# A change to a kernel

A Trainium2 kernel in Tile for eight cores. Each change is traced through the code before it is run; then its result is given, and at the end why.

## The inputs

From the reference program:

~~~python
kernel_name = 'mk_seq_postln_d2_jaxref_r8_9cd775'
~~~

The reference program's inputs, by name, type and shape, before any split over the cores:

~~~text
L0_attn_x: bfloat16 [1, 2048, 128]
L0_attn_Q_w: bfloat16 [16, 128, 64]
L0_attn_Q_b: bfloat16 [16, 64]
L0_attn_K_w: bfloat16 [16, 128, 64]
L0_attn_K_b: bfloat16 [16, 64]
L0_attn_V_w: bfloat16 [16, 128, 64]
L0_attn_V_b: bfloat16 [16, 64]
L0_attn_O_w: bfloat16 [16, 64, 128]
L0_attn_O_b: bfloat16 [128]
L0_ffn_w1_w: bfloat16 [512, 128]
L0_ffn_w1_s: bfloat16 [512]
L0_ffn_w2_w: bfloat16 [512, 128]
L0_ffn_w2_s: bfloat16 [512]
L0_ffn_h1_w: bfloat16 [512, 512]
L0_ffn_h1_s: bfloat16 [512]
L0_ffn_h2_w: bfloat16 [512, 512]
L0_ffn_h2_s: bfloat16 [512]
L0_ffn_w3_w: bfloat16 [128, 512]
L0_ffn_w3_s: bfloat16 [128]
L1_attn_wq: bfloat16 [128, 128]
L1_attn_bq: bfloat16 [128]
L1_attn_wk: bfloat16 [128, 128]
L1_attn_bk: bfloat16 [128]
L1_attn_wv: bfloat16 [128, 128]
L1_attn_bv: bfloat16 [128]
L1_attn_wo: bfloat16 [128, 128]
L1_attn_bo: bfloat16 [128]
L1_attn_wfq: bfloat16 [128, 128]
L1_attn_bfq: bfloat16 [128]
L1_attn_wfg: bfloat16 [128, 128]
L1_attn_bfg: bfloat16 [128]
L1_attn_up: bfloat16 [16, 1, 8]
L1_attn_uz: bfloat16 [16, 1, 8]
L1_ffn_W: bfloat16 [128, 128]
L1_ffn_b: bfloat16 [128]
L1_ffn_lora_down: bfloat16 [4, 100]
L1_ffn_lora_up: bfloat16 [50, 4]
L1_ffn_down_aux: bfloat16 [100, 128]
L1_ffn_up_aux: bfloat16 [128, 50]
~~~

## The kernel

This version passes the check below. Parts that the changes do not touch are left out, as marked.

~~~python
import ml_dtypes
import numpy as np
import concourse.bass as bass
from concourse import mybir
DT = mybir.dt
ACT = mybir.ActivationFunctionType
ALU = mybir.AluOpType
AX = mybir.AxisListType
F32, BF, F16, F32R, I32 = DT.float32, DT.bfloat16, DT.float16, DT.float32r, DT.int32
ET = mybir.EngineType
NLE = "natural_log_exp_and_others"
EPS = 1e-5
NCB = 128 + 128 + 256 + 128 + 16
def input_shard_spec():
    return {}
def _consts():
    p = np.arange(128)
    ident = np.eye(128, dtype=np.float32)
    step = (np.arange(128)[None, :] - p[:, None] >= 0).astype(np.float32)
    half = np.zeros((128, 2, 128), np.float32)
    half[:, 0, :64] = 1
    half[:, 1, 64:] = 1
    cen = ident - 1.0 / 128
    blk = (p[:, None] // 8 == np.arange(16)[None, :]).astype(np.float32)
    cb = np.concatenate([ident, step, half.reshape(128, 256), cen, blk], axis=1)
    j = (8 * np.arange(256)[None, :] + np.arange(8)[:, None]).reshape(-1)
    jc = j - 1024
    jl = jc & 7
    jh = jc - jl
    sq = jc.astype(np.int64) ** 2
    s2 = (sq >> 12) << 12
    s1 = ((sq >> 4) & 255) << 4
    s0 = sq & 15
    one = np.ones_like(jc)
    jf = np.stack([-s2, -s1, -s0, jh, jl, -one] * 3 + [one]).astype(np.float32)
    sel = np.zeros((19, 4, 32), np.float32)
    for i in range(18):
        sel[i, :, 8 + i] = 1
    sel = np.repeat(sel.reshape(19, 1, 128), 4, axis=1).reshape(19, 512)
    rid = (8 * (128 * np.arange(2)[None, None, :] + p[None, :, None]) + np.arange(8)[:, None, None]).astype(np.float32)
    b16 = lambda a: np.ascontiguousarray(a).astype(ml_dtypes.bfloat16)
    return b16(cb), b16(jf), b16(sel), np.ascontiguousarray(rid)
def kernel(tc, ins, outs):
    nc = tc.nc
    groups = [list(range(8))]
    cb_d, jf_d, sel_d, rid_d = (
        nc.inline_tensor(a, name=n) for a, n in zip(_consts(), ("c_big", "c_jf", "c_sel", "c_rid"))
    )
    x_d = ins["L0_attn_x"][0]
    out_d = outs[0][0]
    wp = tc.alloc_tile_pool(name="w", bufs=1)
    PSUM = bass.MemoryType.PSUM
    psS = tc.alloc_tile_pool(name="psS", bufs=2, space=PSUM)
    psX = tc.alloc_tile_pool(name="psX", bufs=1, space=PSUM)
    psM = [tc.alloc_tile_pool(name=f"psM{i}", bufs=1, space=PSUM) for i in range(2)]
    sp0 = tc.alloc_tile_pool(name="l0s", bufs=1)
    def T(shape, dt, name, pool=None, **kw):
        return (pool or wp).tile(list(shape), dt, name=name, **kw)
    V, S, G, P, Y = nc.vector, nc.scalar, nc.gpsimd, nc.tensor, nc.sync
    MM = lambda o, l, r, st=True, sp=True: P.matmul(o, l, r, start=st, stop=sp)
    def slot():
        return psS.tile([128, 2, 512], F32, name="st")
    def slotx():
        return psX.tile([128, 2, 512], F32, name="px")
    cnt = [0]
    def bank(dt=F32, i=None):
        if i is None:
            i = cnt[0] % 2
            cnt[0] += 1
        return psM[i].tile([128, 512 if dt == F32 else 1024], dt, name=f"bank{i}", tag=f"bank{i}")
# ... lines 71 to 73 left out
    cb = T([128, NCB], BF, "cb")
# ... lines 75 to 78 left out
    ow = T([128, 8, 128], BF, "ow", sp0)
    xT = T([128, 1, 2048], BF, "xT")
    xk = T([128, 16, 128], BF, "xk")
    NB = 22
# ... lines 83 to 87 left out
    S.dma_start(out=cb[:, 0:128], in_=cb_d[:, 0:128])
# ... lines 89 to 92 left out
    S.dma_start(out=kw[:, 0:4], in_=hv("L0_attn_K_w")[:, 0:4])
    Y.dma_start(out=qw[:, 0:4], in_=hv("L0_attn_Q_w")[:, 0:4])
    S.dma_start(out=brow[0:8], in_=r2("L0_attn_Q_b"))
    Y.dma_start_transpose(out=xT[:], in_=x_d)
    Y.dma_start(out=cb[:, 128:NCB], in_=cb_d[:, 128:NCB])
    Y.dma_start(out=xk[:], in_=xkv)
    Y.dma_start(out=kw[:, 4:16], in_=hv("L0_attn_K_w")[:, 4:16])
    Y.dma_start(out=qw[:, 4:16], in_=hv("L0_attn_Q_w")[:, 4:16])
    Y.dma_start(out=vw[:], in_=hv("L0_attn_V_w"))
    Y.dma_start(out=ow[:], in_=ins["L0_attn_O_w"].rearrange("(g a) d m -> (a d) g m", a=2))
    Y.dma_start(out=brow[8:16], in_=r2("L0_attn_V_b"))
    for i, n in enumerate(("bq", "bv", "bfq", "bfg")):
        Y.dma_start(out=brow[16 + i : 17 + i], in_=rowv("L1_attn_" + n))
    for i, n in enumerate(("up", "uz")):
        Y.dma_start(out=brow[20 + i : 21 + i], in_=ins["L1_attn_" + n].rearrange("h o d -> o (h d)"))
    r1 = T([1, 4, 128], BF, "r1")
    for i, n in enumerate(("L1_attn_bq", "L1_attn_bo", "L1_ffn_b", "L0_attn_O_b")):
        Y.dma_start(out=r1[:, i], in_=rowv(n))
# ... lines 111 to 114 left out
    w3t = T([128, 4, 128], BF, "w3t", sp0)
    sb = T([128, 4, 512], BF, "sb", sp0)
    sb3 = T([128, 128], BF, "sb3", sp0)
    for i, n in enumerate(("w1", "w2", "h1", "h2")):
        Y.dma_start(out=sb[:, i], in_=ins[f"L0_ffn_{n}_s"][None, :].broadcast_to([128, 512]))
    Y.dma_start(out=sb3[:], in_=ins["L0_ffn_w3_s"][None, :].broadcast_to([128, 128]))
    wqt = T([128, 1, 128], BF, "wqt", sp0)
    for n, t in (("w1", w1t), ("w2", w2t), ("h1", h1t), ("h2", h2t), ("w3", w3t)):
        Y.dma_start_transpose(out=t[:], in_=ins[f"L0_ffn_{n}_w"][:, :])
    Y.dma_start_transpose(out=wqt[:], in_=ins["L1_attn_wq"][:, :])
    wl = T([128, 7, 128], BF, "wl")
    for i, n in enumerate(("attn_wq", "attn_wk", "attn_wv", "attn_wfq", "attn_wfg", "ffn_W", "attn_wo")):
        Y.dma_start(out=wl[:, i], in_=ins["L1_" + n][:, :])
    wop = T([128, 4, 128], BF, "wop", sp0)
    G.memset(wop[:].bitcast(F32), 0.0)
    wov = ins["L1_attn_wo"].rearrange("(g a d) m -> a d g m", a=4, d=8)
    for a in range(4):
        Y.dma_start(out=wop[32 * a : 32 * a + 8], in_=wov[a])
    jf = T([19, 2048], BF, "jf")
    sel = T([19, 4, 4, 32], BF, "sel")
    Y.dma_start(out=jf[:], in_=jf_d[:, :])
    Y.dma_start(out=sel[:], in_=sel_d[:, :].rearrange("i (g a d) -> i g a d", g=4, a=4))
    Y.dma_start(
        out=sel[18:19, :, :, 0:8], in_=ins["L1_attn_bk"].rearrange("(o g a d) -> o g a d", o=1, g=4, a=4)
    )
    dax = T([100, 128], BF, "dax", sp0)
    uax = T([128, 50], BF, "uax", sp0)
    ldn = T([4, 100], BF, "ldn", sp0)
    lup = T([50, 4], BF, "lup", sp0)
    Y.dma_start(out=dax[:], in_=ins["L1_ffn_down_aux"][:, :])
    Y.dma_start(out=uax[:], in_=ins["L1_ffn_up_aux"][:, :])
    Y.dma_start(out=ldn[:], in_=ins["L1_ffn_lora_down"][:, :])
    Y.dma_start(out=lup[:], in_=ins["L1_ffn_lora_up"][:, :])
    rid = T([128, 2], F32, "rid")
    Y.dma_start(out=rid[:], in_=rid_d[bass.ds(pid_s, 1)].rearrange("e p b -> (e p) b"))
    ident = cb[:, 0:128]
    half = cb[:, 256:512].rearrange("p (h c) -> p h c", h=2)
    cen = cb[:, 512:640]
    blk = cb[:, 640:656]
# ... lines 154 to 160 left out
    wkT = T([128, 8, 128], F32R, "wkT")
    def wk_transposes(lo, hi, eng):
        t = bank(BF)
        for g in range(lo, hi):
            P.transpose(t[:, 128 * (g - lo) : 128 * (g - lo) + 128], kw[:, 2 * g : 2 * g + 2].rearrange("p a d -> p (a d)"), ident)
        src = t[:, 0 : 128 * (hi - lo)].rearrange("p (g m) -> p g m", g=hi - lo)
        if eng is S:
            S.copy(wkT[:, lo:hi], src)
        else:
            V.tensor_copy(wkT[:, lo:hi], src)
# ... lines 171 to 177 left out
    def q_group(g):
        t = bank()
        for k in range(2):
            MM(t[:, 256 * k : 256 * k + 256], qw[:, 4 * g + 2 * k : 4 * g + 2 * k + 2].rearrange("p a d -> p (a d)"), xoT[:])
        for k in range(2):
            S.activation(
                qT[:, 2 * g + k], t[:, 256 * k : 256 * k + 256], ACT.Identity, bias=qb8[:, 2 * g + k : 2 * g + k + 1], scale=0.125
            )
    def y_group(g, par):
        t = bank()
        r = slice(64 * par, 64 * par + 64)
        for k in range(2):
            MM(t[:, 256 * k : 256 * k + 256], wkT[r, 2 * g + k], qT[r, 2 * g + k])
        V.tensor_copy(Yt[:, g, par::2], t[:].rearrange("p (k q) -> p k q", k=2))
    q_group(0)
    y_group(0, 0)
    y_group(0, 1)
    mask = T([128, 16], BF, "mask", sp0)
    V.tensor_copy(
        mask[:], cb[:, bass.ds(pid_v + 128, 128)].rearrange("p (t e) -> p t e", e=8)[:, :, 0]
    )
    ones_b = T([128, 256], BF, "ones_b", sp0)
# ... lines 200 to 209 left out
    G.memset(okl[:], 0.0)
    ok1 = T([128, 256], F32, "ok1")
    G.memset(ok1[:], 1.0)
    pairs = [(0,), (4, 12), (7, 9), (1, 15), (2, 14), (3, 13), (5, 11), (6, 10), (8,)]
    tiles = [(g, pr) for g in range(4) for pr in pairs]
    NT = len(tiles)
    stile, ptile, px, acc = {}, {}, {}, {}
    ABASE = (0, 256, 448, 560)
    AW = (256, 192, 112, 64)
    fresh = (0, 4, 9, 12)
    def segs(pr):
        off, res = 0, []
        for k in pr:
            n = 256 - 16 * k
            res.append((k, off, n))
            off += 2 * n
        return res, off
    def qk(i):
        g, pr = tiles[i]
        st = slot()
        stile[i] = st
        for k, off, n in segs(pr)[0]:
            for b in range(2):
                MM(
                    st[:, b, off : off + 2 * n].rearrange("p (h n) -> p h n", h=2),
                    xT[:, 0, 128 * k : 128 * k + 128],
                    Yt[:, g, 2 * b : 2 * b + 2, 16 * k : 256],
                )
    def ex(i):
        g, pr = tiles[i]
        sg, w = segs(pr)
        pt = sp0.tile([128, 2, 512], BF, name="pt", bufs=4)
        ptile[i] = pt
        S.activation(pt[:, :, 0:w], stile.pop(i)[:, :, 0:w], ACT.Exp)
        if g not in acc:
            acc[g] = sp0.tile([128, 4, 624], BF, name="acc", bufs=2)
        A = acc[g]
        for (k, off, n), e in zip(sg, (V, G)):
            v = pt[:, :, off : off + 2 * n].rearrange("p b (h n) -> p b h n", h=2)
            e.tensor_tensor(
                v[:, :, :, 0:16],
                v[:, :, :, 0:16],
                mask[:, None, None, :].broadcast_to([128, 2, 2, 16]),
                ALU.mult,
            )
        for k, off, n in sg:
            if k == 8:
                continue
            v = pt[:, :, off : off + 2 * n].rearrange("p b (h n) -> p b h n", h=2)
            jj = 2 if k == 9 else k // 4
            base = ABASE[jj] + AW[jj] - n
            av = A[:, :, base : base + n].rearrange("p (b h) n -> p b h n", b=2)
            if k in fresh:
                V.tensor_copy(av, v)
            else:
                V.tensor_tensor(av, av, v, ALU.add)
    lastpt = {}
    def av(i):
        g, pr = tiles[i]
        if g not in px:
            px[g] = slotx()
        pt = ptile.pop(i)
        if pr == (8,):
            lastpt[g] = pt
        for k, off, n in segs(pr)[0]:
            for b in range(2):
                MM(
                    px[g][:, b].rearrange("p (h n) -> p h n", h=2)[:, :, 16 * k : 256],
                    xk[:, k],
                    pt[:, b, off : off + 2 * n].rearrange("p (h n) -> p h n", h=2),
                    st=(k == 0),
                    sp=(k == 8),
                )
    pxs, rl, lnl = {}, {}, {}
    ctxT = T([128, 8, 256], F32R, "ctxT")
    def px_evac(g, engs):
        pxs[g] = sp0.tile([128, 4, 256], F32R, name="pxs", bufs=2)
        v = pxs[g][:].rearrange("p (b h) n -> p b (h n)", b=2)
        for b, e in enumerate(engs):
            (e.tensor_copy if e is V else e.copy)(v[:, b], px[g][:, b])
    def merge(g):
        A = acc[g]
        for jj in (2, 1, 0):
            o, o2, w2 = ABASE[jj], ABASE[jj + 1], AW[jj + 1]
            lo = o + AW[jj] - w2
            V.tensor_tensor(A[:, :, lo : lo + w2], A[:, :, lo : lo + w2], A[:, :, o2 : o2 + w2], ALU.add)
    def l_phase(g):
        A = acc[g]
        t = bank()
        tv = t[:].rearrange("p (k n) -> p k n", k=2)
        pv = lastpt[g][:, :, 0:256].rearrange("p b (h n) -> p b h n", h=2)
        for par in range(2):
            MM(tv, half[:, par], A[:, par::2, 0:256], st=(par == 0), sp=False)
        for par in range(2):
            MM(tv[:, :, 128:256], half[:, par], pv[:, :, par], st=False, sp=(par == 1))
        ln = lnl[g] = wp.tile([128, 512], F32, name="lnl", bufs=2)
        S.activation(ln[:], t[:], ACT.Ln)
        rl[g] = sp0.tile([128, 512], F32, name="rl", bufs=2)
        S.activation(rl[g][:], ln[:], ACT.Exp, scale=-1.0)
    def ln_check(g):
        tmp = wp.tile([128, 512], F32, name="lsq", bufs=1)
        G.tensor_tensor(tmp[:], lnl[g][:], lnl[g][:], ALU.mult)
        G.tensor_tensor(okl[:], okl[:], tmp[:], ALU.add)
    def ctx_phase(g, split=False):
        t = bank()
        for k in range(2):
            for par in range(2):
                MM(t[:, 256 * k : 256 * k + 256], vwp[:, 4 * g + 2 * k + par], pxs[g][:, 2 * k + par], st=(par == 0), sp=(par == 1))
        if split:
            for k in range(2):
                V.tensor_tensor(ctxT[:, 2 * g + k], t[:, 256 * k : 256 * k + 256], rl[g][:, 256 * k : 256 * k + 256], ALU.mult)
        else:
            V.tensor_tensor(ctxT[:, 2 * g : 2 * g + 2].rearrange("p k n -> p (k n)"), t[:], rl[g][:], ALU.mult)
    vwp = T([128, 16, 128], F32R, "vwp")
# ... lines 324 to 327 left out
    h2r = T([128, 4, 512], F32R, "h2r")
    w3s = T([128, 4, 128], F32, "w3s", sp0)
    w3r = T([128, 4, 128], F32R, "w3r")
    wor = T([128, 4, 128], F32R, "wor")
    va = T([128, 16, 16, 32], BF, "va")
    vap = va[:].rearrange("p a b c -> p (a b c)").bitcast(F32)
    zf = T([128, 8, 64], BF, "zf", sp0)
    wkp = T([128, 4, 4, 32], BF, "wkp")
    fq = T([128, 2, 16, 32], BF, "fq")
    wqb = T([128, 128], F32R, "wqb")
    bqr = T([1, 128], F32R, "bqr")
    def row_mean(name, src, n):
        m = T([src.shape[0], n], F32, name, sp0)
        V.tensor_reduce(m[:], src, axis=AX.X, op=ALU.add)
        V.tensor_scalar(m[:], m[:], 1.0 / 128, None, ALU.mult)
        return m
    mo, m3, mw = {}, {}, {}
    def p_v(par):
        G.tensor_copy(vwp[:, par::2, 64 * par : 64 * par + 64], vw[:, par::2])
        G.tensor_copy(vwp[:, par::2, 64 - 64 * par : 128 - 64 * par], zf[:])
    def p_ow(hf):
        r = slice(4 * hf, 4 * hf + 4)
        G.tensor_tensor(owr[:, r], ow[:, r], mo[0][:, r][:, :, None].broadcast_to([128, 4, 128]), ALU.subtract)
    def p_misc():
        G.memset(wkp[:].rearrange("p a b c -> p (a b c)").bitcast(F32), 0.0)
        G.tensor_copy(wkp[:, :, :, 0:8], wl[:, 1].rearrange("p (g a d) -> p g a d", g=4, a=4))
        G.memset(fq[:].rearrange("p a b c -> p (a b c)").bitcast(F32), 0.0)
        G.tensor_copy(wqb[:], wl[:, 0])
        G.tensor_copy(bqr[:], r1[:, 0])
    gprep = [lambda: G.memset(zf[:].rearrange("p a b -> p (a b)").bitcast(F32), 0.0), lambda: p_v(0), lambda: p_v(1)]
    gprep += [lambda: G.tensor_tensor(w1r[:], w1t[:, 0], sb[:, 0], ALU.mult)]
    gprep += [lambda: G.tensor_tensor(w2r[:], w2t[:, 0], sb[:, 1], ALU.mult)]
    gprep += [lambda: p_ow(0), lambda: p_ow(1)]
    for k in range(4):
        gprep.append(lambda k=k: G.tensor_tensor(h1r[:, k], h1t[:, k], sb[:, 2], ALU.mult))
    gprep += [lambda: G.tensor_tensor(w3s[:], w3t[:], sb3[:, None, :].broadcast_to([128, 4, 128]), ALU.mult)]
    for k in range(4):
        gprep.append(lambda k=k: G.tensor_tensor(h2r[:, k], h2t[:, k], sb[:, 3], ALU.mult))
    gprep += [lambda: G.tensor_tensor(w3r[:], w3s[:], m3[0][:, :, None].broadcast_to([128, 4, 128]), ALU.subtract)]
    gprep += [p_misc]
    for k in range(4):
        gprep.append(lambda k=k: G.memset(vap[:, 1024 * k : 1024 * k + 1024], 0.0))
    gprep += [lambda: G.memset(va[:, :, :, 8:9], 1.0)]
    gprep += [lambda: G.tensor_tensor(wor[:], wop[:], mw[0][:, :, None].broadcast_to([128, 4, 128]), ALU.subtract)]
    bcol = T([128, NB], F32, "bcol")
    bcol_r = T([128, 8], F32R, "bcol_r")
    bcb = T([128, 2], BF, "bcb")
    cr0 = T([1, 128], F32R, "cr0")
    rc = T([1, 4, 128], F32, "rc")
    wqfg = T([128, 2, 128], F32R, "wqfg")
    c1 = T([128, 1], F32, "c1")
    crow1 = T([1, 128], F32R, "crow1")
    wfT = T([128, 128], F32R, "wfT")
    bfr = T([1, 128], F32R, "bfr")
    upzB = T([128, 32], F32R, "upzB")
    Jf = T([128, 128], F32R, "Jf")
    def const0():
        t = bank(BF)
        P.transpose(t[:, 0:NB], brow[:], cb[0:NB, 0:NB])
        V.tensor_copy(bcol[:], t[:, 0:NB])
        V.tensor_copy(bcol_r[:], t[:, 8:16])
        V.tensor_copy(bcb[:], t[:, 16:18])
        m = row_mean("m_r1", r1[:], 4)
        V.tensor_tensor(rc[:], r1[:], m[:, :, None].broadcast_to([1, 4, 128]), ALU.subtract)
        V.tensor_copy(bfr[:], rc[:, 2])
        V.tensor_scalar(upzB[:, 0:16], blk, bcol[:, 20:21], None, ALU.mult)
        V.tensor_scalar(upzB[:, 16:32], blk, bcol[:, 21:22], None, ALU.mult)
        V.tensor_scalar(Jf[:], ident, 0.0, 1.0 / 128, ALU.mult, ALU.add)
    def const1():
        t = bank()
        for g in range(8):
            MM(t[0:1, 0:128], bcol_r[:, g : g + 1], owr[:, g], st=(g == 0), sp=(g == 7))
        V.tensor_tensor(cr0[:], t[0:1, 0:128], rc[:, 3], ALU.add)
    def prep_l1_a():
        t = bank()
        rhs = wl[:, 3:5].rearrange("p a m -> p (a m)")
        MM(t[:, 0:256], wqt[:, 0], rhs)
        MM(t[:, 256:257], wl[:, 3], bcb[:, 0:1], st=True, sp=False)
        MM(t[:, 256:257], wl[:, 4], bcb[:, 0:1], st=False, sp=True)
        MM(t[0:1, 384:512], bcb[:, 1:2], wl[:, 6])
        V.tensor_copy(wqfg[:].rearrange("p a m -> p (a m)"), t[:, 0:256])
        ca = T([128, 1], F32, "ca")
        V.tensor_tensor(ca[:], bcol[:, 18:19], bcol[:, 19:20], ALU.add)
        V.tensor_tensor(c1[:], t[:, 256:257], ca[:], ALU.add)
        cd = T([1, 128], F32, "cd")
        V.tensor_tensor(cd[:], t[0:1, 384:512], r1[:, 1], ALU.add)
        m = row_mean("m_cd", cd[:], 1)
        V.tensor_scalar(crow1[:], cd[:], m[:, 0:1], None, ALU.subtract)
    def prep_l1_b():
        ldT = T([100, 4], BF, "ldT", sp0)
        uaT = T([50, 128], BF, "uaT", sp0)
        t = bank(BF)
        P.transpose(t[0:100, 0:4], ldn[:], cb[0:4, 0:4])
        P.transpose(t[0:50, 128:256], uax[:], ident)
        V.tensor_copy(ldT[:], t[0:100, 0:4])
        V.tensor_copy(uaT[:], t[0:50, 128:256])
        t = bank()
        MM(t[0:4, 0:128], ldT[:], dax[:])
        MM(t[0:4, 128:256], lup[:], uaT[:])
        t12 = T([4, 256], BF, "t12", sp0)
        V.tensor_copy(t12[:], t[0:4, 0:256])
        t = bank()
        MM(t[:, 0:128], wl[:, 5], ident, st=True, sp=False)
        MM(t[:, 0:128], ident, ident, st=False, sp=False)
        MM(t[:, 0:128], t12[:, 0:128], t12[:, 128:256], st=False, sp=True)
        m = row_mean("m_wf", t[:, 0:128], 1)
        V.tensor_scalar(wfT[:], t[:, 0:128], m[:, 0:1], None, ALU.subtract)
    qk(0)
    qk(1)
    for i in range(NT + 1):
        g = i // 9
        s = i % 9
        if i < NT:
            ex(i)
        if i + 2 < NT:
            qk(i + 2)
        if i > 0:
            av(i - 1)
        if s == 0 and g > 0:
            px_evac(g - 1, (V, S) if g < 4 else (V, V))
            l_phase(g - 1)
        if i == NT:
            break
        if s == 7:
            merge(g)
        if s == 3 and g > 0:
            ln_check(g - 1)
        if g < 3:
            if g == 0 and s == 0:
                wk_transposes(2, 8, V)
            if s == 3:
                q_group(g + 1)
            if s == 4:
                y_group(g + 1, 0)
            if s == 5:
                y_group(g + 1, 1)
        if s == 2 and g > 0:
            ctx_phase(g - 1)
        if i >= 1 and gprep:
            gprep.pop(0)()
        if g == 0 and s == 4:
            mo[0] = row_mean("m_ow", ow[:], 8)
        if g == 1 and s == 3:
            m3[0] = row_mean("m_w3", w3s[:], 4)
        if g == 1 and s == 6:
            const0()
        if g == 2 and s == 4:
            mw[0] = row_mean("m_wo", wop[:], 4)
        if g == 2 and s == 6:
            const1()
        if g == 2 and s == 7:
            prep_l1_a()
        if g == 3 and s == 3:
            prep_l1_b()
    while gprep:
        gprep.pop(0)()
    ln_check(3)
    def o_proj(first):
        d = slot()[:, 0, 0:256]
        MM(d, cen, xoT[:], st=True, sp=False)
        MM(d, cr0[:], ones_r[:], st=False, sp=False)
        for g in range(6):
            MM(d, owr[:, g], ctxT[:, g], st=False, sp=False)
        if first:
            ctx_phase(3, split=True)
        for g in (6, 7):
            MM(d, owr[:, g], ctxT[:, g], st=False, sp=(g == 7))
        return d
    d_first = o_proj(True)
    sp0.release()
    sm = tc.alloc_tile_pool(name="sm", bufs=1)
    x2T = T([128, 256], F32R, "x2T")
    pay = T([128, 258], F16, "pay")
    def rstd(d, nm, sq_eng):
        sq = T([128, 256], F32R, "sq", sm)
        if sq_eng is S:
# ... lines 504 to 515 left out
    def mid(first):
# ... lines 517 to 531 left out
                c = 2 * k + o
                MM(fb[:, k, 256 * o : 256 * o + 256], w2r[:, 128 * c : 128 * c + 128], x1T[:])
            V.tensor_tensor(f2(hh, k), fb[:, k], f2(sa, k), ALU.mult)
        d2 = bank()
        dd = d2[:, 0:256]
        src = hh
        for li, wr in enumerate((h1r, h2r)):
            fc = slot()
            dst = T([128, 4, 256], F32R, f"hx{li}", sm)
            def hm(c, k):
                MM(fc[:, c // 2, 256 * (c % 2) : 256 * (c % 2) + 256], wr[:, k, 128 * c : 128 * c + 128], src[:, k], st=(k == 0), sp=(k == 3))
# ... lines 543 to 560 left out
    def unsafe_flag(ok, name):
        m = T([128, 1], F32, name + "m")
        V.tensor_reduce(m[:], ok[:], axis=AX.X, op=ALU.min)
        t = bank()
        MM(t[0:1, 0:1], m[:], ones_c[:])
        f = T([1, 1], I32, name + "f")
        V.tensor_scalar(f[:], t[0:1, 0:1], 127.5, None, ALU.is_lt)
        return nc.values_load(f[0:1, 0:1], min_val=0, max_val=1)
    def soft_rows(st, pn, sm_pool, src=None):
        mx = T([128, 2], F32, "fmx", sm_pool)
        for i in range(2):
            V.tensor_reduce(mx[:, i : i + 1], st[i], axis=AX.XY, op=ALU.max)
        nm = T([128, 1], F32, "fnm", sm_pool)
# ... lines 574 to 583 left out
    def to_keys(pn, sm_pool):
        pk = T([128, 16, 128], BF, "fpk", sm_pool)
        for q4 in range(2):
            t = bank(BF)
            for k in range(8):
                P.transpose(t[:, 128 * k : 128 * k + 128], pn[:, 8 * q4 + k], ident)
            V.tensor_copy(pk[:, 8 * q4 : 8 * q4 + 8], t[:].rearrange("p (k n) -> p k n", k=8))
        return pk
    def l0_exact():
        fb = tc.alloc_tile_pool(name="fb0", bufs=1)
# ... lines 594 to 634 left out
    xg = T([128, 8, 258], F16, "xg")
    with tc.collective(replica_groups=groups, shared_outs=[xg[:]], sems=1) as cc:
        (recv,) = cc.sems
        inc = cc.remote_dma_broadcast_einops(xg[:].bitcast(DT.int16), pay[:].bitcast(DT.int16), remote_sem=recv, repeat="R p f -> S p R f")
        cc.wait_inc(recv, inc, acquire=[xg[:]])
    S.preload_act_table(ACT.Tanh)
    cq = bank(i=0)
    mp = bank(i=1)
    MM(cq[:, 0:256], wqfg[:, 0], x2T[:])
    for b in range(2):
# ... lines 645 to 647 left out
        V.tensor_scalar(
            fq[:, b, :, 0:8], o.rearrange("p (h d) -> p h d", h=16), float(1 / np.sqrt(8.0)), None, ALU.mult
        )
    sl = tc.alloc_tile_pool(name="sl1", bufs=1)
    fk = T([128, 4, 8, 256], BF, "fk", sl)
    def kfeat_mm(g, c, t):
        tv = t.rearrange("p (r n) -> p r n", r=2)
        MM(tv, wkp[:, g].rearrange("p a d -> p (a d)"), xg[:, 2 * c : 2 * c + 2, 0:256], st=True, sp=False)
        MM(t, sel[:, g].rearrange("p a d -> p (a d)"), jf[:, 512 * c : 512 * c + 512], st=False, sp=True)
    def kfeat(g, c):
        t = bank(i=1)
        kfeat_mm(g, c, t[:])
        V.tensor_copy(fk[:, g, 2 * c : 2 * c + 2], t[:].rearrange("p (r n) -> p r n", r=2))
    def kfeat2(g, c2, t):
        for c in range(2):
            kfeat_mm(g, 2 * c2 + c, t[:, c])
        S.copy(fk[:, g, 4 * c2 : 4 * c2 + 4].rearrange("p r n -> p (r n)"), t[:].rearrange("p r n -> p (r n)"))
    def vproj2(c2, t):
        for u in range(8):
            s = 8 * c2 + u
            MM(t[:, u // 4, 128 * (u % 4) : 128 * (u % 4) + 128], xg[:, s // 2, 128 * (s % 2) : 128 * (s % 2) + 128], wl[:, 2])
        S.copy(
            va[:, 8 * c2 : 8 * c2 + 8, :, 0:8],
            t[:].rearrange("p a n -> p (a n)").rearrange("p (u h d) -> p u h d", u=8, h=16),
        )
# ... lines 673 to 677 left out
    tb = T([128, 1], F32, "tb")
    V.scalar_tensor_tensor(tb[:], mp[:, 0:1], 1.0 / 2048, c1[:], ALU.mult, ALU.add)
    cT = T([128, 256], F32R, "cT")
    S.activation(cT[:], cq[:, 0:256], ACT.Tanh, bias=tb[:])
    kt0 = slot()
    kfeat_mm(0, 0, kt0[:, 0])
    for b in range(2):
        MM(mp[:, 64 + 32 * b : 96 + 32 * b], cT[:, 128 * b : 128 * b + 128], upzB[:])
    ez = T([128, 2, 2, 16], F32, "ez")
    S.activation(ez[:], mp[:, 64:128].rearrange("p (b i h) -> p i b h", b=2, i=2), ACT.Exp, scale=-1.0)
    ezv = ez[:].rearrange("p i b h -> p i (b h)")
    fx = T([128, 6, 32], F32, "fx")
    S.activation(
        fx[:, 0:3], ezv[:, 1:2].broadcast_to([128, 3, 32]), ACT.Square, scale=float(np.sqrt(2.0) / 2048.0), bias=c2048[:]
    )
    kfeat_mm(0, 1, kt0[:, 1])
    S.copy(fk[:, 0, 0:4].rearrange("p r n -> p (r n)"), kt0[:].rearrange("p r n -> p (r n)"))
    kfeat2(0, 1, slot())
    vproj2(0, slotx())
    vproj2(1, slot())
    one = T([128, 32], F32, "one")
# ... lines 699 to 730 left out
        if g == 0:
            V.tensor_copy(fqT[:, 0], t[:, 0:256])
    V.tensor_copy(fqT[:, 1:4], t[:, 256:1024].rearrange("p (g n) -> p g n", g=3))
    t1 = [(g, hp, kp) for g in range(4) for kp in range(8) for hp in range(2)]
    N1 = len(t1)
    st1, pt1, lb1 = {}, {}, {}
    def qk1(i):
        g, hp, kp = t1[i]
        st = slotx() if i % 3 == 2 else slot()
        st1[i] = st
        for u in range(2):
            for a in range(2):
                h = 2 * hp + a
                r = slice(32 * h, 32 * h + 32)
                MM(st[:, a, 256 * u : 256 * u + 256], fk[r, g, kp, 128 * u : 128 * u + 128], fqT[r, g])
    def ex1(i):
        pt = sl.tile([128, 2, 512], BF, name="pt1", bufs=3)
        pt1[i] = pt
        S.activation(pt[:], st1.pop(i)[:], ACT.Exp)
    o1b = bank(i=0)
    def o1(g):
        return o1b[:, 256 * (g % 2) : 256 * (g % 2) + 256]
    def av1(i):
        g, hp, kp = t1[i]
        pt = pt1.pop(i)
        for u in range(2):
            for a in range(2):
                h = 2 * hp + a
                s = 2 * kp + u
                MM(
                    o1(g)[32 * h : 32 * h + 32],
                    va[:, s, 4 * g + h],
                    pt[:, a, 256 * u : 256 * u + 256],
                    st=(s == 0),
                    sp=(s == 15),
                )
    cn = T([128, 4, 256], F32R, "cn")
    def norm1(g, last=False):
        lb = T([128, 256], F32, "lb1", sl, bufs=2)
        V.stream_shuffle(lb[:], o1(g), [8] * 32)
        rb = T([128, 256], F32, "rb1", sl, bufs=2)
        if last:
            ll = T([128, 256], F32, "ll1", sl)
            S.activation(ll[:], lb[:], ACT.Ln)
            S.activation(rb[:], ll[:], ACT.Exp, scale=-1.0)
        else:
            V.reciprocal(rb[:], lb[:])
        V.tensor_tensor(cn[:, g], o1(g), rb[:], ALU.mult)
        tmp = T([128, 256], F32, "rchk", sl)
        V.tensor_scalar(tmp[:], lb[:], 1e30, 1e-20, ALU.min, ALU.max)
        V.tensor_tensor(tmp[:], tmp[:], lb[:], ALU.is_equal)
        V.tensor_tensor(ok1[:], ok1[:], tmp[:], ALU.mult)
    qk1(0)
    qk1(1)
    for i in range(N1):
        g, hp, kp = t1[i]
        ex1(i)
        if i + 2 < N1:
            qk1(i + 2)
        if i >= 1:
            av1(i - 1)
            if t1[i - 1][1:] == (1, 7):
                norm1(t1[i - 1][0])
        if g < 3 and kp >= 2 and hp == 0 and kp < 6:
            kfeat(g + 1, kp - 2)
    av1(N1 - 1)
    S.preload_act_table_set(NLE)
    norm1(3, last=True)
    y4 = T([128, 2, 128], BF, "y4")
    ci2 = T([128, 128], F32R, "ci2")
    V.tensor_copy(ci2[:], cen)
    def tail(first):
        d3 = bank(i=1)[:, 0:256]
        MM(d3, ci2[:], x2T[:], st=True, sp=False)
# ... lines 805 to 825 left out
    def l1_exact():
        fb = tc.alloc_tile_pool(name="fb1", bufs=1)
# ... lines 828 to 860 left out
~~~

## The check

Each version is built for the chip and then run in the instruction-level simulator with its race detector on. The run must end, and the outputs must be finite and agree with the reference within bounds. A version can fail by a data race, a semaphore race, a deadlock, NaN or inf, wrong values, a read of memory that it has not written, or a refusal by the build. The simulator fills memory that was never written with NaN and refuses most reads of bytes that still belong to an earlier tile. Tile gives a tile its slot at its first write; tiles of one tag take their slots in the order in which the code first writes them, while other ready work may be reordered; a deadlock over slots is found when the kernel is built.

## Change 1, to the kernel above

~~~diff
--- before.py
+++ after.py
@@ -32,20 +32,14 @@
     s1 = ((sq >> 4) & 255) << 4
     s0 = sq & 15
     one = np.ones_like(jc)
-    jf = np.stack([-s2, -s1, -s0, jh, jl, -one] * 3 + [one]).astype(np.float32)
-    sel = np.zeros((19, 4, 32), np.float32)
-    for i in range(18):
-        sel[i, :, 8 + i] = 1
-    sel = np.repeat(sel.reshape(19, 1, 128), 4, axis=1).reshape(19, 512)
+    jf = np.stack([-s2, -s1, -s0, jh, jl, -one] * 3).astype(np.float32)
     rid = (8 * (128 * np.arange(2)[None, None, :] + p[None, :, None]) + np.arange(8)[:, None, None]).astype(np.float32)
     b16 = lambda a: np.ascontiguousarray(a).astype(ml_dtypes.bfloat16)
-    return b16(cb), b16(jf), b16(sel), np.ascontiguousarray(rid)
+    return b16(cb), b16(jf), np.ascontiguousarray(rid)
 def kernel(tc, ins, outs):
     nc = tc.nc
     groups = [list(range(8))]
-    cb_d, jf_d, sel_d, rid_d = (
-        nc.inline_tensor(a, name=n) for a, n in zip(_consts(), ("c_big", "c_jf", "c_sel", "c_rid"))
-    )
+    cb_d, jf_d, rid_d = (nc.inline_tensor(a, name=n) for a, n in zip(_consts(), ("c_big", "c_jf", "c_rid")))
     x_d = ins["L0_attn_x"][0]
     out_d = outs[0][0]
     wp = tc.alloc_tile_pool(name="w", bufs=1)
@@ -118,29 +112,29 @@
     for i, n in enumerate(("w1", "w2", "h1", "h2")):
         Y.dma_start(out=sb[:, i], in_=ins[f"L0_ffn_{n}_s"][None, :].broadcast_to([128, 512]))
     Y.dma_start(out=sb3[:], in_=ins["L0_ffn_w3_s"][None, :].broadcast_to([128, 128]))
-    wqt = T([128, 1, 128], BF, "wqt", sp0)
+    wqt = T([128, 1, 128], BF, "wqt")
     for n, t in (("w1", w1t), ("w2", w2t), ("h1", h1t), ("h2", h2t), ("w3", w3t)):
         Y.dma_start_transpose(out=t[:], in_=ins[f"L0_ffn_{n}_w"][:, :])
     Y.dma_start_transpose(out=wqt[:], in_=ins["L1_attn_wq"][:, :])
     wl = T([128, 7, 128], BF, "wl")
     for i, n in enumerate(("attn_wq", "attn_wk", "attn_wv", "attn_wfq", "attn_wfg", "ffn_W", "attn_wo")):
         Y.dma_start(out=wl[:, i], in_=ins["L1_" + n][:, :])
-    wop = T([128, 4, 128], BF, "wop", sp0)
+    wop = T([128, 4, 128], BF, "wop")
     G.memset(wop[:].bitcast(F32), 0.0)
     wov = ins["L1_attn_wo"].rearrange("(g a d) m -> a d g m", a=4, d=8)
     for a in range(4):
         Y.dma_start(out=wop[32 * a : 32 * a + 8], in_=wov[a])
-    jf = T([19, 2048], BF, "jf")
-    sel = T([19, 4, 4, 32], BF, "sel")
-    Y.dma_start(out=jf[:], in_=jf_d[:, :])
-    Y.dma_start(out=sel[:], in_=sel_d[:, :].rearrange("i (g a d) -> i g a d", g=4, a=4))
-    Y.dma_start(
-        out=sel[18:19, :, :, 0:8], in_=ins["L1_attn_bk"].rearrange("(o g a d) -> o g a d", o=1, g=4, a=4)
-    )
-    dax = T([100, 128], BF, "dax", sp0)
-    uax = T([128, 50], BF, "uax", sp0)
-    ldn = T([4, 100], BF, "ldn", sp0)
-    lup = T([50, 4], BF, "lup", sp0)
+    cj = T([128, 2048], BF, "cj")
+    G.memset(cj[:].bitcast(F32), 0.0)
+    for a in range(4):
+        Y.dma_start(out=cj[32 * a + 8 : 32 * a + 26], in_=jf_d[:, :])
+    bkr = T([4, 4, 32], BF, "bkr", sp0)
+    G.memset(bkr[:], 0.0)
+    Y.dma_start(out=bkr[:, :, 0:8], in_=ins["L1_attn_bk"].rearrange("(g a d) -> g a d", g=4, a=4))
+    dax = T([100, 128], BF, "dax")
+    uax = T([128, 50], BF, "uax")
+    ldn = T([4, 100], BF, "ldn")
+    lup = T([50, 4], BF, "lup")
     Y.dma_start(out=dax[:], in_=ins["L1_ffn_down_aux"][:, :])
     Y.dma_start(out=uax[:], in_=ins["L1_ffn_up_aux"][:, :])
     Y.dma_start(out=ldn[:], in_=ins["L1_ffn_lora_down"][:, :])
@@ -179,6 +173,7 @@
         t = bank()
         for k in range(2):
             MM(t[:, 256 * k : 256 * k + 256], qw[:, 4 * g + 2 * k : 4 * g + 2 * k + 2].rearrange("p a d -> p (a d)"), xoT[:])
+        yield
         for k in range(2):
             S.activation(
                 qT[:, 2 * g + k], t[:, 256 * k : 256 * k + 256], ACT.Identity, bias=qb8[:, 2 * g + k : 2 * g + k + 1], scale=0.125
@@ -188,10 +183,14 @@
         r = slice(64 * par, 64 * par + 64)
         for k in range(2):
             MM(t[:, 256 * k : 256 * k + 256], wkT[r, 2 * g + k], qT[r, 2 * g + k])
+        yield
         V.tensor_copy(Yt[:, g, par::2], t[:].rearrange("p (k q) -> p k q", k=2))
-    q_group(0)
-    y_group(0, 0)
-    y_group(0, 1)
+    def now(gen):
+        for _ in gen:
+            pass
+    now(q_group(0))
+    now(y_group(0, 0))
+    now(y_group(0, 1))
     mask = T([128, 16], BF, "mask", sp0)
     V.tensor_copy(
         mask[:], cb[:, bass.ds(pid_v + 128, 128)].rearrange("p (t e) -> p t e", e=8)[:, :, 0]
@@ -210,6 +209,15 @@
     G.memset(okl[:], 0.0)
     ok1 = T([128, 256], F32, "ok1")
     G.memset(ok1[:], 1.0)
+    zf = T([128, 8, 64], BF, "zf", sp0)
+    wkp = T([128, 4, 4, 32], BF, "wkp")
+    fq = T([128, 2, 16, 32], BF, "fq")
+    va = T([128, 16, 16, 32], BF, "va")
+    G.memset(zf[:].rearrange("p a b -> p (a b)").bitcast(F32), 0.0)
+    G.memset(wkp[:].rearrange("p a b c -> p (a b c)").bitcast(F32), 0.0)
+    G.memset(fq[:].rearrange("p a b c -> p (a b c)").bitcast(F32), 0.0)
+    G.memset(va[:].rearrange("p a b c -> p (a b c)").bitcast(F32), 0.0)
+    G.memset(va[:, :, :, 8:9], 1.0)
     pairs = [(0,), (4, 12), (7, 9), (1, 15), (2, 14), (3, 13), (5, 11), (6, 10), (8,)]
     tiles = [(g, pr) for g in range(4) for pr in pairs]
     NT = len(tiles)
@@ -243,7 +251,6 @@
         S.activation(pt[:, :, 0:w], stile.pop(i)[:, :, 0:w], ACT.Exp)
         if g not in acc:
             acc[g] = sp0.tile([128, 4, 624], BF, name="acc", bufs=2)
-        A = acc[g]
         for (k, off, n), e in zip(sg, (V, G)):
             v = pt[:, :, off : off + 2 * n].rearrange("p b (h n) -> p b h n", h=2)
             e.tensor_tensor(
@@ -252,7 +259,10 @@
                 mask[:, None, None, :].broadcast_to([128, 2, 2, 16]),
                 ALU.mult,
             )
-        for k, off, n in sg:
+    def adds(i):
+        g, pr = tiles[i]
+        A, pt = acc[g], ptile[i]
+        for k, off, n in segs(pr)[0]:
             if k == 8:
                 continue
             v = pt[:, :, off : off + 2 * n].rearrange("p b (h n) -> p b h n", h=2)
@@ -287,12 +297,11 @@
         v = pxs[g][:].rearrange("p (b h) n -> p b (h n)", b=2)
         for b, e in enumerate(engs):
             (e.tensor_copy if e is V else e.copy)(v[:, b], px[g][:, b])
-    def merge(g):
+    def merge(g, jj):
         A = acc[g]
-        for jj in (2, 1, 0):
-            o, o2, w2 = ABASE[jj], ABASE[jj + 1], AW[jj + 1]
-            lo = o + AW[jj] - w2
-            V.tensor_tensor(A[:, :, lo : lo + w2], A[:, :, lo : lo + w2], A[:, :, o2 : o2 + w2], ALU.add)
+        o, o2, w2 = ABASE[jj], ABASE[jj + 1], AW[jj + 1]
+        lo = o + AW[jj] - w2
+        V.tensor_tensor(A[:, :, lo : lo + w2], A[:, :, lo : lo + w2], A[:, :, o2 : o2 + w2], ALU.add)
     def l_phase(g):
         A = acc[g]
         t = bank()
@@ -302,6 +311,7 @@
             MM(tv, half[:, par], A[:, par::2, 0:256], st=(par == 0), sp=False)
         for par in range(2):
             MM(tv[:, :, 128:256], half[:, par], pv[:, :, par], st=False, sp=(par == 1))
+        yield
         ln = lnl[g] = wp.tile([128, 512], F32, name="lnl", bufs=2)
         S.activation(ln[:], t[:], ACT.Ln)
         rl[g] = sp0.tile([128, 512], F32, name="rl", bufs=2)
@@ -315,6 +325,7 @@
         for k in range(2):
             for par in range(2):
                 MM(t[:, 256 * k : 256 * k + 256], vwp[:, 4 * g + 2 * k + par], pxs[g][:, 2 * k + par], st=(par == 0), sp=(par == 1))
+        yield
         if split:
             for k in range(2):
                 V.tensor_tensor(ctxT[:, 2 * g + k], t[:, 256 * k : 256 * k + 256], rl[g][:, 256 * k : 256 * k + 256], ALU.mult)
@@ -329,15 +340,10 @@
     w3s = T([128, 4, 128], F32, "w3s", sp0)
     w3r = T([128, 4, 128], F32R, "w3r")
     wor = T([128, 4, 128], F32R, "wor")
-    va = T([128, 16, 16, 32], BF, "va")
-    vap = va[:].rearrange("p a b c -> p (a b c)").bitcast(F32)
-    zf = T([128, 8, 64], BF, "zf", sp0)
-    wkp = T([128, 4, 4, 32], BF, "wkp")
-    fq = T([128, 2, 16, 32], BF, "fq")
     wqb = T([128, 128], F32R, "wqb")
     bqr = T([1, 128], F32R, "bqr")
     def row_mean(name, src, n):
-        m = T([src.shape[0], n], F32, name, sp0)
+        m = T([src.shape[0], n], F32, name)
         V.tensor_reduce(m[:], src, axis=AX.X, op=ALU.add)
         V.tensor_scalar(m[:], m[:], 1.0 / 128, None, ALU.mult)
         return m
@@ -349,31 +355,25 @@
         r = slice(4 * hf, 4 * hf + 4)
         G.tensor_tensor(owr[:, r], ow[:, r], mo[0][:, r][:, :, None].broadcast_to([128, 4, 128]), ALU.subtract)
     def p_misc():
-        G.memset(wkp[:].rearrange("p a b c -> p (a b c)").bitcast(F32), 0.0)
         G.tensor_copy(wkp[:, :, :, 0:8], wl[:, 1].rearrange("p (g a d) -> p g a d", g=4, a=4))
-        G.memset(fq[:].rearrange("p a b c -> p (a b c)").bitcast(F32), 0.0)
         G.tensor_copy(wqb[:], wl[:, 0])
         G.tensor_copy(bqr[:], r1[:, 0])
-    gprep = [lambda: G.memset(zf[:].rearrange("p a b -> p (a b)").bitcast(F32), 0.0), lambda: p_v(0), lambda: p_v(1)]
+    gprep = [lambda: p_v(0), lambda: p_v(1)]
     gprep += [lambda: G.tensor_tensor(w1r[:], w1t[:, 0], sb[:, 0], ALU.mult)]
     gprep += [lambda: G.tensor_tensor(w2r[:], w2t[:, 0], sb[:, 1], ALU.mult)]
-    gprep += [lambda: p_ow(0), lambda: p_ow(1)]
+    gprep += [lambda: G.tensor_tensor(w3s[:], w3t[:], sb3[:, None, :].broadcast_to([128, 4, 128]), ALU.mult)]
     for k in range(4):
         gprep.append(lambda k=k: G.tensor_tensor(h1r[:, k], h1t[:, k], sb[:, 2], ALU.mult))
-    gprep += [lambda: G.tensor_tensor(w3s[:], w3t[:], sb3[:, None, :].broadcast_to([128, 4, 128]), ALU.mult)]
+    gprep += [lambda: p_ow(0), lambda: p_ow(1)]
     for k in range(4):
         gprep.append(lambda k=k: G.tensor_tensor(h2r[:, k], h2t[:, k], sb[:, 3], ALU.mult))
     gprep += [lambda: G.tensor_tensor(w3r[:], w3s[:], m3[0][:, :, None].broadcast_to([128, 4, 128]), ALU.subtract)]
     gprep += [p_misc]
-    for k in range(4):
-        gprep.append(lambda k=k: G.memset(vap[:, 1024 * k : 1024 * k + 1024], 0.0))
-    gprep += [lambda: G.memset(va[:, :, :, 8:9], 1.0)]
-    gprep += [lambda: G.tensor_tensor(wor[:], wop[:], mw[0][:, :, None].broadcast_to([128, 4, 128]), ALU.subtract)]
     bcol = T([128, NB], F32, "bcol")
+    bkc = T([128, 4], F32, "bkc")
     bcol_r = T([128, 8], F32R, "bcol_r")
     bcb = T([128, 2], BF, "bcb")
     cr0 = T([1, 128], F32R, "cr0")
-    rc = T([1, 4, 128], F32, "rc")
     wqfg = T([128, 2, 128], F32R, "wqfg")
     c1 = T([128, 1], F32, "c1")
     crow1 = T([1, 128], F32R, "crow1")
@@ -384,21 +384,37 @@
     def const0():
         t = bank(BF)
         P.transpose(t[:, 0:NB], brow[:], cb[0:NB, 0:NB])
+        P.transpose(t[:, 32:36], bkr[:].rearrange("g a e -> g (a e)"), cb[0:4, 0:4])
+        yield
         V.tensor_copy(bcol[:], t[:, 0:NB])
-        V.tensor_copy(bcol_r[:], t[:, 8:16])
-        V.tensor_copy(bcb[:], t[:, 16:18])
-        m = row_mean("m_r1", r1[:], 4)
-        V.tensor_tensor(rc[:], r1[:], m[:, :, None].broadcast_to([1, 4, 128]), ALU.subtract)
-        V.tensor_copy(bfr[:], rc[:, 2])
-        V.tensor_scalar(upzB[:, 0:16], blk, bcol[:, 20:21], None, ALU.mult)
-        V.tensor_scalar(upzB[:, 16:32], blk, bcol[:, 21:22], None, ALU.mult)
+        V.tensor_copy(bkc[:], t[:, 32:36])
+    def const0b():
+        yield
+        V.tensor_copy(bcol_r[:], bcol[:, 8:16])
+        V.tensor_copy(bcb[:], bcol[:, 16:18])
         V.tensor_scalar(Jf[:], ident, 0.0, 1.0 / 128, ALU.mult, ALU.add)
+    def center(dst, src, nm):
+        m = row_mean("m_" + nm, src, 1)
+        V.tensor_scalar(dst, src, m[:, 0:1], None, ALU.subtract)
+    obc = T([1, 128], F32, "obc")
+    def const0c():
+        yield
+        center(obc[:], r1[:, 3], "ob")
     def const1():
         t = bank()
         for g in range(8):
             MM(t[0:1, 0:128], bcol_r[:, g : g + 1], owr[:, g], st=(g == 0), sp=(g == 7))
-        V.tensor_tensor(cr0[:], t[0:1, 0:128], rc[:, 3], ALU.add)
+        yield
+        V.tensor_tensor(cr0[:], t[0:1, 0:128], obc[:], ALU.add)
+    def mean_part(m, src, lo, hi, last):
+        yield
+        V.tensor_reduce(m[:, lo:hi], src[:, lo:hi], axis=AX.X, op=ALU.add)
+        if last:
+            V.tensor_scalar(m[:], m[:], 1.0 / 128, None, ALU.mult)
     def prep_l1_a():
+        center(bfr[:], r1[:, 2], "bf")
+        V.tensor_scalar(upzB[:, 0:16], blk, bcol[:, 20:21], None, ALU.mult)
+        V.tensor_scalar(upzB[:, 16:32], blk, bcol[:, 21:22], None, ALU.mult)
         t = bank()
         rhs = wl[:, 3:5].rearrange("p a m -> p (a m)")
         MM(t[:, 0:256], wqt[:, 0], rhs)
@@ -411,11 +427,12 @@
         V.tensor_tensor(c1[:], t[:, 256:257], ca[:], ALU.add)
         cd = T([1, 128], F32, "cd")
         V.tensor_tensor(cd[:], t[0:1, 384:512], r1[:, 1], ALU.add)
-        m = row_mean("m_cd", cd[:], 1)
-        V.tensor_scalar(crow1[:], cd[:], m[:, 0:1], None, ALU.subtract)
+        center(crow1[:], cd[:], "cd")
+        m = row_mean("m_wo", wop[:], 4)
+        G.tensor_tensor(wor[:], wop[:], m[:, :, None].broadcast_to([128, 4, 128]), ALU.subtract)
     def prep_l1_b():
-        ldT = T([100, 4], BF, "ldT", sp0)
-        uaT = T([50, 128], BF, "uaT", sp0)
+        ldT = T([100, 4], BF, "ldT")
+        uaT = T([50, 128], BF, "uaT")
         t = bank(BF)
         P.transpose(t[0:100, 0:4], ldn[:], cb[0:4, 0:4])
         P.transpose(t[0:50, 128:256], uax[:], ident)
@@ -424,7 +441,7 @@
         t = bank()
         MM(t[0:4, 0:128], ldT[:], dax[:])
         MM(t[0:4, 128:256], lup[:], uaT[:])
-        t12 = T([4, 256], BF, "t12", sp0)
+        t12 = T([4, 256], BF, "t12")
         V.tensor_copy(t12[:], t[0:4, 0:256])
         t = bank()
         MM(t[:, 0:128], wl[:, 5], ident, st=True, sp=False)
@@ -432,53 +449,66 @@
         MM(t[:, 0:128], t12[:, 0:128], t12[:, 128:256], st=False, sp=True)
         m = row_mean("m_wf", t[:, 0:128], 1)
         V.tensor_scalar(wfT[:], t[:, 0:128], m[:, 0:1], None, ALU.subtract)
+    mo[0] = T([128, 8], F32, "m_ow")
+    m3[0] = T([128, 4], F32, "m_w3")
+    vprep = {
+        (0, 6): lambda: mean_part(mo[0], ow, 0, 2, False),
+        (0, 7): lambda: mean_part(mo[0], ow, 2, 4, False),
+        (0, 8): lambda: mean_part(mo[0], ow, 4, 6, False),
+        (1, 3): lambda: mean_part(mo[0], ow, 6, 8, True),
+        (1, 8): lambda: const0(),
+        (2, 3): lambda: const0b(),
+        (2, 6): lambda: const0c(),
+        (1, 6): lambda: mean_part(m3[0], w3s, 0, 2, False),
+        (1, 7): lambda: mean_part(m3[0], w3s, 2, 4, True),
+        (2, 8): lambda: const1(),
+    }
+    pend = []
     qk(0)
     qk(1)
-    for i in range(NT + 1):
-        g = i // 9
-        s = i % 9
-        if i < NT:
-            ex(i)
+    for i in range(NT):
+        g, s = i // 9, i % 9
+        ex(i)
+        for a in pend:
+            now(a)
+        pend = []
         if i + 2 < NT:
             qk(i + 2)
         if i > 0:
             av(i - 1)
+        aux = None
         if s == 0 and g > 0:
-            px_evac(g - 1, (V, S) if g < 4 else (V, V))
-            l_phase(g - 1)
-        if i == NT:
-            break
-        if s == 7:
-            merge(g)
-        if s == 3 and g > 0:
-            ln_check(g - 1)
+            px_evac(g - 1, (V, S))
+            aux = l_phase(g - 1)
+        if s == 1 and g > 0:
+            aux = ctx_phase(g - 1)
         if g < 3:
             if g == 0 and s == 0:
                 wk_transposes(2, 8, V)
-            if s == 3:
-                q_group(g + 1)
+            if s == 2:
+                aux = q_group(g + 1)
             if s == 4:
-                y_group(g + 1, 0)
+                aux = y_group(g + 1, 0)
             if s == 5:
-                y_group(g + 1, 1)
-        if s == 2 and g > 0:
-            ctx_phase(g - 1)
-        if i >= 1 and gprep:
+                aux = y_group(g + 1, 1)
+        if (g, s) in vprep:
+            aux = vprep[(g, s)]()
+        if aux is not None:
+            next(aux)
+            pend.append(aux)
+        adds(i)
+        if s == 6:
+            merge(g, 2)
+        if s == 7:
+            merge(g, 1)
+            merge(g, 0)
+        if s == 3 and g > 0:
+            ln_check(g - 1)
+        if i >= 8 and gprep:
             gprep.pop(0)()
-        if g == 0 and s == 4:
-            mo[0] = row_mean("m_ow", ow[:], 8)
-        if g == 1 and s == 3:
-            m3[0] = row_mean("m_w3", w3s[:], 4)
-        if g == 1 and s == 6:
-            const0()
-        if g == 2 and s == 4:
-            mw[0] = row_mean("m_wo", wop[:], 4)
-        if g == 2 and s == 6:
-            const1()
-        if g == 2 and s == 7:
-            prep_l1_a()
-        if g == 3 and s == 3:
-            prep_l1_b()
+    av(NT - 1)
+    px_evac(3, (V, V))
+    now(l_phase(3))
     while gprep:
         gprep.pop(0)()
     ln_check(3)
@@ -489,7 +519,7 @@
         for g in range(6):
             MM(d, owr[:, g], ctxT[:, g], st=False, sp=False)
         if first:
-            ctx_phase(3, split=True)
+            now(ctx_phase(3, split=True))
         for g in (6, 7):
             MM(d, owr[:, g], ctxT[:, g], st=False, sp=(g == 7))
         return d
@@ -532,6 +562,9 @@
                 c = 2 * k + o
                 MM(fb[:, k, 256 * o : 256 * o + 256], w2r[:, 128 * c : 128 * c + 128], x1T[:])
             V.tensor_tensor(f2(hh, k), fb[:, k], f2(sa, k), ALU.mult)
+        if first:
+            prep_l1_a()
+            prep_l1_b()
         d2 = bank()
         dd = d2[:, 0:256]
         src = hh
@@ -650,18 +683,27 @@
         )
     sl = tc.alloc_tile_pool(name="sl1", bufs=1)
     fk = T([128, 4, 8, 256], BF, "fk", sl)
-    def kfeat_mm(g, c, t):
+    def kfeat_mm(g, c, t, full):
         tv = t.rearrange("p (r n) -> p r n", r=2)
-        MM(tv, wkp[:, g].rearrange("p a d -> p (a d)"), xg[:, 2 * c : 2 * c + 2, 0:256], st=True, sp=False)
-        MM(t, sel[:, g].rearrange("p a d -> p (a d)"), jf[:, 512 * c : 512 * c + 512], st=False, sp=True)
+        MM(tv, wkp[:, g].rearrange("p a d -> p (a d)"), xg[:, 2 * c : 2 * c + 2, 0:256], st=True, sp=not full)
+        if full:
+            MM(t, ident, cj[:, 512 * c : 512 * c + 512], st=False, sp=True)
     def kfeat(g, c):
         t = bank(i=1)
-        kfeat_mm(g, c, t[:])
-        V.tensor_copy(fk[:, g, 2 * c : 2 * c + 2], t[:].rearrange("p (r n) -> p r n", r=2))
-    def kfeat2(g, c2, t):
+        kfeat_mm(g, c, t[:], False)
+        V.scalar_tensor_tensor(
+            fk[:, g, 2 * c : 2 * c + 2].rearrange("p r n -> p (r n)"), t[:], bkc[:, g : g + 1], cj[:, 512 * c : 512 * c + 512], ALU.add, ALU.add
+        )
+    def kfeat2(g, c2, t, mm=True):
         for c in range(2):
-            kfeat_mm(g, 2 * c2 + c, t[:, c])
-        S.copy(fk[:, g, 4 * c2 : 4 * c2 + 4].rearrange("p r n -> p (r n)"), t[:].rearrange("p r n -> p (r n)"))
+            if mm:
+                kfeat_mm(g, 2 * c2 + c, t[:, c], True)
+        S.activation(
+            fk[:, g, 4 * c2 : 4 * c2 + 4].rearrange("p r n -> p (r n)"),
+            t[:].rearrange("p r n -> p (r n)"),
+            ACT.Identity,
+            bias=bkc[:, g : g + 1],
+        )
     def vproj2(c2, t):
         for u in range(8):
             s = 8 * c2 + u
@@ -680,7 +722,7 @@
     cT = T([128, 256], F32R, "cT")
     S.activation(cT[:], cq[:, 0:256], ACT.Tanh, bias=tb[:])
     kt0 = slot()
-    kfeat_mm(0, 0, kt0[:, 0])
+    kfeat_mm(0, 0, kt0[:, 0], True)
     for b in range(2):
         MM(mp[:, 64 + 32 * b : 96 + 32 * b], cT[:, 128 * b : 128 * b + 128], upzB[:])
     ez = T([128, 2, 2, 16], F32, "ez")
@@ -690,8 +732,8 @@
     S.activation(
         fx[:, 0:3], ezv[:, 1:2].broadcast_to([128, 3, 32]), ACT.Square, scale=float(np.sqrt(2.0) / 2048.0), bias=c2048[:]
     )
-    kfeat_mm(0, 1, kt0[:, 1])
-    S.copy(fk[:, 0, 0:4].rearrange("p r n -> p (r n)"), kt0[:].rearrange("p r n -> p (r n)"))
+    kfeat_mm(0, 1, kt0[:, 1], True)
+    kfeat2(0, 0, kt0, False)
     kfeat2(0, 1, slot())
     vproj2(0, slotx())
     vproj2(1, slot())
@@ -731,11 +773,11 @@
         if g == 0:
             V.tensor_copy(fqT[:, 0], t[:, 0:256])
     V.tensor_copy(fqT[:, 1:4], t[:, 256:1024].rearrange("p (g n) -> p g n", g=3))
-    t1 = [(g, hp, kp) for g in range(4) for kp in range(8) for hp in range(2)]
+    t1 = [(g, kp, hp) for g in range(4) for kp in range(8) for hp in range(2)]
     N1 = len(t1)
     st1, pt1, lb1 = {}, {}, {}
     def qk1(i):
-        g, hp, kp = t1[i]
+        g, kp, hp = t1[i]
         st = slotx() if i % 3 == 2 else slot()
         st1[i] = st
         for u in range(2):
@@ -744,23 +786,24 @@
                 r = slice(32 * h, 32 * h + 32)
                 MM(st[:, a, 256 * u : 256 * u + 256], fk[r, g, kp, 128 * u : 128 * u + 128], fqT[r, g])
     def ex1(i):
-        pt = sl.tile([128, 2, 512], BF, name="pt1", bufs=3)
+        pt = sl.tile([128, 2, 512], BF, name="pt1", bufs=5)
         pt1[i] = pt
         S.activation(pt[:], st1.pop(i)[:], ACT.Exp)
     o1b = bank(i=0)
     def o1(g):
         return o1b[:, 256 * (g % 2) : 256 * (g % 2) + 256]
     def av1(i):
-        g, hp, kp = t1[i]
-        pt = pt1.pop(i)
+        g, kp, hp = t1[i]
+        if hp == 0:
+            return
+        pts = [pt1.pop(i - 1), pt1.pop(i)]
         for u in range(2):
-            for a in range(2):
-                h = 2 * hp + a
+            for h in range(4):
                 s = 2 * kp + u
                 MM(
                     o1(g)[32 * h : 32 * h + 32],
                     va[:, s, 4 * g + h],
-                    pt[:, a, 256 * u : 256 * u + 256],
+                    pts[h // 2][:, h % 2, 256 * u : 256 * u + 256],
                     st=(s == 0),
                     sp=(s == 15),
                 )
@@ -783,16 +826,17 @@
     qk1(0)
     qk1(1)
     for i in range(N1):
-        g, hp, kp = t1[i]
+        g, kp, hp = t1[i]
+        s = 2 * kp + hp
         ex1(i)
         if i + 2 < N1:
             qk1(i + 2)
         if i >= 1:
             av1(i - 1)
-            if t1[i - 1][1:] == (1, 7):
-                norm1(t1[i - 1][0])
-        if g < 3 and kp >= 2 and hp == 0 and kp < 6:
-            kfeat(g + 1, kp - 2)
+            if s == 0:
+                norm1(g - 1)
+        if g < 3 and s in (3, 6, 9, 12):
+            kfeat(g + 1, s // 3 - 1)
     av1(N1 - 1)
     S.preload_act_table_set(NLE)
     norm1(3, last=True)
~~~

### Trace

1. The diff in order:
 - `_consts` drops `sel` and the ones row. `jf` becomes 18 rows and three constants are returned.
 - `wqt`, `wop`, `dax`, `uax`, `ldn`, `lup` move from `sp0` to `wp`. `jf`/`sel` give way to `cj` [128,2048] and `bkr` [4,4,32].
 - `q_group`, `y_group`, `l_phase`, `ctx_phase`, `const0`, `const1` become generators driven by `now` and `pend`.
 - Memsets of `zf`, `wkp`, `fq`, `va` move ahead of the loop.
 - `adds` is split from `ex`, and `merge` is split by `jj`.
 - `gprep` is reordered. `row_mean` goes to `wp`. `center`, `mean_part`, `vprep` are added and `rc` is removed.
 - `prep_l1_a` and `prep_l1_b` move into `mid`.
 - `kfeat*` add `cj` and `bkc`. `t1` is retupled, `pt1` gets 5 buffers, and `av1` handles two tiles at once.

2. Constants. `_consts` returns `cb, jf, rid`, and the zip has three names. Old `sel` sent row i to partitions 32a+8+i for every g. The new DMA writes `cj[32 * a + 8 : 32 * a + 26]` with 18 rows, the same places. The remaining rows come from `G.memset(cj[:].bitcast(F32), 0.0)`, issued earlier on the same tile, so Tile orders the DMAs after it. `MM(t, ident, cj[...])` is [128,128] by [128,512], one bank.

3. Bias. `bkr[g, a, 0:8]` receives `L1_attn_bk`, and the rest is memset. Its transpose is [4,128] into `t[:, 32:36]`, giving `bkc[32a+d, g]`, which matches the old `sel` row 18. Does the second transpose harm the first in the bf16 bank? The Trainium skill says a 2-byte transpose writes pairs into whole words and clears bits but not data. Counts 22 and 4 are even and both starts are word aligned, so each element lands at its own place.

4. `kfeat` on VectorE: in0 is PSUM `t[:]`, in1 is SBUF `cj`, and the scalar is the fp32 SBUF column. One tensor input from PSUM is allowed. Output is bf16 in SBUF, [128,512]. `sp=not full` closes a lone matmul when `full` is False. `kfeat2` adds `cj` on TensorE and `bkc` as the activation bias, so each path adds each term once. `kfeat2(0, 0, kt0, False)` reads both halves, which two `kfeat_mm(..., True)` calls filled.

5. Can one aux overwrite another? Group aux use s=0,1 (g>0) and s=2,4,5 (g<3). `vprep` keys have s=6,7,8 or 3. No collision. Every aux is finished at the following i before another bank is requested. At i=35 no aux is made, and the last one, at (3,1), finishes at i=29. Nothing is dropped.

6. Generator order by hand, g=0: `q_group(1)` matmuls at i=2, with activations at i=3. `y_group(1,0)` runs at 4 and is copied at 5; `y_group(1,1)` runs at 5 and is copied at 6. The first `qk` of group 1 is `qk(9)`, issued at i=7, after both copies. `wk_transposes(2, 8, V)` was issued at i=0. For g=1: `px_evac(0)` and the `l_phase(0)` matmuls come at i=9. `ln` and `rl` are written at i=10, `ctx_phase(0)` matmuls run at 10, and its multiply by `rl` comes at 11. `ln_check(0)` is at 12. After the loop, `av(35)`, `px_evac(3)` and `now(l_phase(3))` precede `ctx_phase(3)`.

7. Accumulators. Region 3 takes keys 12, 15, 14, 13 at s=1,3,4,5, so `merge(g, 2)` at s=6 sees all of it. Key 10 enters region 2 at s=7 through `adds`, which stands before `merge(g, 1)`. Key 6 enters region 1 there too. Key 8 is skipped and read through `lastpt`. Does `adds(i)` still find its tile? `av(i)` pops it one iteration later. The sum is complete.

8. `gprep` starts at i=8: `p_v` 8 and 9, `w1r` 10, `w2r` 11, `w3s` 12, `h1r` 13–16, `p_ow` 17 and 18, `h2r` 19–22, `w3r` 23, `p_misc` 24. `vwp` is ready before `ctx_phase(0)` at 10. `mean_part(mo[0])` bodies run at 7, 8, 9, 13, the last with the scaling, before 17. The `m3` bodies run at 16 and 17, after `w3s` at 12 and before 23. `const0` bodies run at 18, `const0b` at 22, and `obc` is written at 25. `const1` matmuls at 26 read `bcol_r` and `owr`, both written. Every column is written before its read.

9. Moved preparation. `sp0.release()` stands before `mid`. `prep_l1_a` and `prep_l1_b` read `wqt`, `wop`, `dax`, `uax`, `ldn`, `lup`, `wl`, `r1`, `bcol`, `bcb`; all but the unchanged operands came to `wp`, and those were there already. `ldT`, `uaT`, `t12` and the means are also `wp`. `bkr` and `zf` stay in `sp0` but are read only in the loop. `wor` and `upzB` are now written in `mid`; the printed `upzB` reader follows the collective. Neither prep function contains a yield, so plain calls execute them.

10. Bank parity. The moved preps make four `bank()` calls, an even number, all before `d2 = bank()`, so the alternation at the later unnumbered calls is unchanged. Each prep tile is drained before the tag comes round. The parts of `mid` and `tail` left out are not judged.

11. Layer 1. `t1` is now (g, kp, hp) with unpacking to match. `av1` at odd hp pops i-1 and i; `pts[h // 2][:, h % 2]` picks the head its score was stored under. At most three `pt1` tiles are live when an `ex1` is written, within 5. First trip: `av1(0)` returns, and `av1(1)` at i=2 starts s=0. Last: `av1(63)` ends s=15. `norm1(g - 1)` falls at i=16,32,48, after `av1(i-1)`. `kfeat` at s=3,6,9,12 gives c=0..3, before `qk1(16)` at i=14.

12. Does the interleaving of four heads disturb open accumulations in bank 0? Each head writes its own quadrant, 32h. The Trainium skill says a first matmul clears bits over the bank only in quadrants it writes. The prior group in that quadrant is finished, and its data stays for `norm1`.

13. Space. `pt1` grows by 4096 bytes in `sl`. `wp` loses `sel` (1024) and `rc` (2048) and gains roughly as much. The total cannot be formed from the printed lines, but the growth is small.

14. Nothing failing was found. The riskiest new access is the read of `sp0`-born operands by the preps after the release; the `wp` declarations, as in `wop = T([128, 4, 128], BF, "wop")`, close it. The forecast is a pass, with the unseen part of `mid` and total space as the remaining doubts.

Verdict before the run: it passes the check (chance of passing: 83 in 100).

### Result

The version passed the check.

## Why change 1 passed

A near version read memory that it had not written, or went out of bounds:

~~~text
concourse.bass_interp.WorkerFailure: Worker process crashed during simulation: 1 (exit code 1), 2 (exit code 1), 3 (exit code 1), 4 (exit code 1), 5 (exit code 1), 6 (exit code 1), 7 (exit code 1), 8 (exit code 1)
Worker 1 raised RuntimeError: Attempt to read data for sbuf tensor m_w3_284 (id: 76) accessed memory that's partially uninitialized
(The other workers' errors are in this exception's `raised`, and on stderr.)
~~~

From that version to this one:

~~~diff
--- before.py
+++ after.py
@@ -457,9 +457,9 @@
         (0, 8): lambda: mean_part(mo[0], ow, 4, 6, False),
         (1, 3): lambda: mean_part(mo[0], ow, 6, 8, True),
-        (1, 6): lambda: const0(),
-        (1, 7): lambda: const0b(),
-        (1, 8): lambda: const0c(),
-        (2, 3): lambda: mean_part(m3[0], w3s, 0, 2, False),
-        (2, 6): lambda: mean_part(m3[0], w3s, 2, 4, True),
+        (1, 8): lambda: const0(),
+        (2, 3): lambda: const0b(),
+        (2, 6): lambda: const0c(),
+        (1, 6): lambda: mean_part(m3[0], w3s, 0, 2, False),
+        (1, 7): lambda: mean_part(m3[0], w3s, 2, 4, True),
         (2, 8): lambda: const1(),
     }
~~~

The place most easily broken is `m3[0]`, the row means of `w3s`. The entry ending `m3[0][:, :, None].broadcast_to([128, 4, 128]), ALU.subtract` reads all four columns. `gprep` now starts at `if i >= 8 and gprep`, so the `w3s` product is popped at i=12 and the `w3r` entry at i=23. In the version that passed, `(1, 6)` and `(1, 7)` are i=15 and 16. `mean_part` yields first, so its bodies run from `pend` at i=16 (columns 0 and 1) and i=17 (columns 2 and 3, then the scaling by 1/128). Both come after `w3s` and before `w3r`.

The near version put them at `(2, 3)` and `(2, 6)`, i=21 and 24, so the bodies ran at 22 and 25. At i=23 only columns 0 and 1 were written, and unscaled. The message names `m_w3_284` and says "partially uninitialized", which fits that state. It does not name the reader, but `m3[0]` is made just before the loop, and in the loop `w3r` is the only instruction that reads those columns before i=25.

The rule comes from the code and the checker: Tile can order a read only after writes already traced. `const0`, `const0b` and `const0c` moved to the later places `(1, 8)`, `(2, 3)` and `(2, 6)` and finish at 18, 22 and 25, before `const1` adds `obc` at 27.

The trace in hindsight. The forecast was right. Step 8 decided it: it placed the `m3` bodies at 16 and 17, after `w3s` at 12 and before `w3r` at 23, and so closed the near version's fault before that was known. Step 14 put the chief risk at the `sp0` release instead; the near run shows the `vprep` order was the tighter place.



Steps 9 and 10 rested partly on left-out lines of `mid`, and step 13 formed no total. The pass settles that this version builds, so space suffices, and that the simulator met no fault in the unseen lines. Timing and behaviour on a chip are not run.

To carry over. When deferred preparation is spread over a software schedule, list for each shared tile the iteration at which its generator body really runs, one after its key here, and compare every column's write with the queue position of its reader.
